# A change to a kernel

A Trainium2 kernel in Tile. Each change is traced through the code before it is run; then its result is given, and at the end why.

## The inputs

From the reference program:

~~~python
kernel_name = 'mk_xattn_ffn_d2_seqx_r8_3b5448'
~~~

The reference program's inputs, by name, type and shape:

~~~text
x: float32 [4, 256, 512]
ctx_4096: float32 [4, 1601, 512]
L0_xattn_Wq_d: float32 [512, 64]
L0_xattn_W_qk: float32 [64, 512]
L0_xattn_Wkv_d: float32 [512, 32]
L0_xattn_Wv_u: float32 [32, 512]
L0_ffn_weight_q: int32 [512, 512]
L0_ffn_scale: float32 [512, 4]
L0_ffn_zero_point: float32 [512, 4]
L0_ffn_bias: float32 [512]
L1_xattn_Wq: float32 [1536, 512]
L1_xattn_Wk: float32 [384, 512]
L1_xattn_Wv: float32 [384, 512]
L1_xattn_Wo: float32 [512, 1536]
L1_ffn_W: float32 [512, 512]
L1_ffn_b: float32 [512]
L1_ffn_A: float32 [512, 32]
L1_ffn_Bmat: float32 [32, 512]
L1_ffn_LiMEs: float32 [8, 32]
~~~

## The kernel

This version passes the check below. Parts that the changes do not touch are left out, as marked.

~~~python
import math
from contextlib import ExitStack
import concourse.bass as bass
import concourse.tile as tile
from concourse import bass_isa, mybir
from concourse._compat import with_exitstack
from concourse.masks import make_identity
F32 = mybir.dt.float32
I32 = mybir.dt.int32
AF = mybir.ActivationFunctionType
ALU = mybir.AluOpType
AX = mybir.AxisListType
P = 128
B, T, D = 4, 256, 512
S = 1601
NQ = T // P
NC = D // P
NT = B * NQ
LN_EPS = 1e-5
H0, L0 = 16, 32
LQ = 64
H1, KV, HD = 16, 4, 96
G = H1 // KV
S1 = T + S
R, E = 32, 8
LORA_SCALE = 16.0 / R
GATE_EPS = 1e-6
def splits(n, size):
    return [(a, min(size, n - a)) for a in range(0, n, size)]
@with_exitstack
def xattn_ffn_x2_kernel(
    ctx: ExitStack,
    tc: tile.TileContext,
    x: bass.AP,
    ctxT: bass.AP,
    wq_d: bass.AP,
    w_qk: bass.AP,
    wkv_d: bass.AP,
    wv_u: bass.AP,
    w0qT: bass.AP,
    scaleT: bass.AP,
    zeroT: bass.AP,
    b0: bass.AP,
    wqT: bass.AP,
    wkT: bass.AP,
    wvT: bass.AP,
    woT: bass.AP,
    w1T: bass.AP,
    b1: bass.AP,
    a_lo: bass.AP,
    b_lo: bass.AP,
    limes: bass.AP,
    limesT: bass.AP,
    out: bass.AP,
):
    nc = tc.nc
    const = ctx.enter_context(tc.tile_pool(name="const", bufs=1))
    big = ctx.enter_context(tc.tile_pool(name="big", bufs=1))
    work = ctx.enter_context(tc.tile_pool(name="work", bufs=2))
    small = ctx.enter_context(tc.tile_pool(name="small", bufs=4))
    psum = ctx.enter_context(
        tc.tile_pool(name="psum", bufs=1, space=bass.MemoryType.PSUM)
    )
    def ptile(name):
        return work.tile([P, 512], F32, tag="p", bufs=2, name=name)
# ... lines 66 to 78 stand in the diff
    held = tc.dram_tile([NT * P, D], F32, name="held")
    def load_x(b):
        for q in range(NQ):
            t = b * NQ + q
            xs[t] = work.tile([P, D], F32, tag="x", bufs=2 * NQ, name=f"x_{t}")
            nc.sync.dma_start(out=xs[t], in_=x[t * P : (t + 1) * P, :])
    def load_ctx(b):
        t = big.tile([P, NC, S], F32, tag="ctxT", name=f"ctxT_{b}")
        for c in range(NC):
# ... lines 88 to 100 stand in the diff
    wv_h = const.tile([P, H0, 33], F32, name="wv_h")
    nc.gpsimd.memset(wv_h, 0.0)
    for r in (0, 64):
        nc.sync.dma_start(
            out=wv_h[r : r + L0, :, 0:32], in_=wv_u.rearrange("l (h d) -> l h d", d=32)
        )
        nc.gpsimd.memset(wv_h[r + 32 : r + 33, :, 32:33], 1.0)
# ... lines 108 to 116 stand in the diff
        sb = ptile(f"w0_scale_{c}")
        nc.sync.dma_start(out=sb, in_=scaleT[c : c + 1, :].to_broadcast([P, D]))
        wf = w0T[:, c, :]
# ... lines 120 to 125 stand in the diff
        t = const.tile([P, k, n], F32, name=name)
        for c in range(k):
            nc.sync.dma_start(out=t[:, c, :], in_=src[c * P : (c + 1) * P, :])
# ... lines 129 to 135 stand in the diff
    nc.sync.dma_start(out=b_rows[R : R + 1, :], in_=b1)
    limesT_sb = const.tile([R, E], F32, name="limesT_sb")
    nc.sync.dma_start(out=limesT_sb, in_=limesT)
    limes_bd = const.tile([B * E, B, R], F32, name="limes_bd")
    nc.gpsimd.memset(limes_bd, 0.0)
    for b in range(B):
        nc.sync.dma_start(out=limes_bd[b * E : (b + 1) * E, b, :], in_=limes)
# ... lines 143 to 158 stand in the diff
                xn,
                xs[b * NQ + q],
                mv[:, q, 0:1],
                rstd[:, q : q + 1],
# ... lines 163 to 365 stand in the diff
                ps[:, : KV * HD],
                lhsT=src[:, c, a : a + P],
                rhs=wvT_sb[:, c, :],
# ... lines 369 to 382 stand in the diff
                ps[:HD, :w],
                lhsT=wkT_sb[:, c, kv * HD : (kv + 1) * HD],
                rhs=src[:, c, a : a + w],
# ... lines 386 to 481 stand in the diff
                ps[:R, :T],
                lhsT=a_sb[:, c, :],
                rhs=xnT[:, c, :],
# ... lines 485 to 508 stand in the diff
            lhsT=zT[:R, b * T + 1 : (b + 1) * T : 2],
            rhs=limesT_sb,
            start=True,
# ... lines 512 to 544 stand in the diff
    nc.gpsimd.partition_all_reduce(top, peak, P, bass_isa.ReduceOp.max)
    inv = small.tile([P, 2], F32, tag="inv", bufs=1, name="inv")
    nc.vector.tensor_scalar(inv, top, GATE_EPS, None, ALU.max)
    nc.vector.reciprocal(inv, inv)
    nc.vector.tensor_scalar(inv, inv, 0.5, None, ALU.mult)
    def gtile(name):
        return small.tile([P, B, E], F32, tag=name, bufs=1, name=name)
    def gcol(name):
        return small.tile([P, B], F32, tag=name, bufs=1, name=name)
    def wide(col):
        return col[:, :, None].to_broadcast([P, B, E])
    logits = gtile("logits")
    nc.vector.tensor_scalar(logits, gate[:, 0], inv[:, 0:1], None, ALU.mult)
    nc.vector.scalar_tensor_tensor(
        logits, gate[:, 1], inv[:, 1:2], logits, ALU.mult, ALU.add
    )
    lmax = gcol("lmax")
    nc.vector.tensor_reduce(lmax, logits, AX.X, ALU.max)
    nc.vector.tensor_tensor(logits, logits, wide(lmax), ALU.subtract)
    probs = gtile("probs")
    nc.scalar.activation(probs, logits, AF.Exp)
    psums = gcol("psums")
    nc.vector.tensor_reduce(psums, probs, AX.X, ALU.add)
    nc.vector.reciprocal(psums, psums)
    nc.vector.tensor_tensor(probs, probs, wide(psums), ALU.mult)
    ranked = gtile("ranked")
    for b in range(B):
        nc.vector.max(ranked[:, b, :], probs[:, b, :])
    sig = gtile("sig")
    nc.vector.tensor_tensor(
        sig, probs, ranked[:, :, 1:2].to_broadcast([P, B, E]), ALU.subtract
    )
    nc.scalar.activation(sig, sig, AF.Exp, scale=-2.0)
    nc.vector.tensor_scalar(sig, sig, 1.0, None, ALU.add)
    nc.vector.reciprocal(sig, sig)
    nc.vector.tensor_tensor(probs, probs, sig, ALU.mult)
    wsums = gcol("wsums")
    nc.vector.tensor_reduce(wsums, probs, AX.X, ALU.add)
    nc.vector.tensor_scalar(wsums, wsums, 1e-9, None, ALU.add)
    nc.vector.reciprocal(wsums, wsums)
    wts = ptile("wts")
    nc.gpsimd.memset(wts[:, :P], 0.0)
    nc.vector.tensor_tensor(
        wts[:, : B * E].rearrange("p (b e) -> p b e", b=B),
        probs,
        wide(wsums),
        ALU.mult,
    )
    ps = aux_psum("wts_tp")
    nc.tensor.transpose(ps[:, :P], wts[:, :P], ident)
    wtsT = ptile("wtsT")
    nc.vector.tensor_copy(wtsT[: B * E, :P], ps[: B * E, :P])
    mix = aux_psum("mix")
    for b in range(B):
        nc.tensor.matmul(
            mix[:R, b * P : (b + 1) * P],
            lhsT=limes_bd[:, b, :],
            rhs=wtsT[: B * E, :P],
            start=True,
            stop=True,
        )
    pairs = zT[:R, :].rearrange("r (a s) -> r a s", s=2)
    nc.vector.scalar_tensor_tensor(
        pairs,
        pairs,
        LORA_SCALE,
        mix[:R, :, None].to_broadcast([R, B * P, 2]),
        ALU.mult,
        ALU.mult,
    )
    for t in range(NT):
        ps = aux_psum(f"out_ps_{t}")
        nc.tensor.matmul(
            ps,
            lhsT=zT[:, t * P : (t + 1) * P],
            rhs=b_rows[: R + 1, :],
            start=True,
            stop=True,
        )
        y = work.tile([P, D], F32, tag="x", bufs=2 * NQ, name=f"y_{t}")
        nc.sync.dma_start(out=y, in_=held[t * P : (t + 1) * P, :])
        nc.vector.tensor_tensor(y, y, ps, ALU.add)
        nc.sync.dma_start(out=out[t * P : (t + 1) * P, :], in_=y)
def kernel(**inputs):
# ... lines 629 to 632 left out
    ins = [
        ("x", a["x"].reshape(B * T, D)),
        ("ctxT", a["ctx_4096"].transpose(0, 2, 1)),
        ("wq_d", a["L0_xattn_Wq_d"]),
        ("w_qk", a["L0_xattn_W_qk"]),
# ... lines 638 to 642 left out
        ("b0", a["L0_ffn_bias"].reshape(1, D)),
        ("wqT", a["L1_xattn_Wq"].T),
        ("wkT", a["L1_xattn_Wk"].T),
        ("wvT", a["L1_xattn_Wv"].T),
        ("woT", a["L1_xattn_Wo"].T),
        ("w1T", a["L1_ffn_W"].T),
        ("b1", a["L1_ffn_b"].reshape(1, D)),
# ... lines 650 to 655 left out
    arrays, args = {}, []
    for name, v in ins:
# ... lines 658 to 660 left out
        args.append(nc.dram_tensor(f"in_{name}", v.shape, dt, kind="ExternalInput").ap())
    args.append(nc.dram_tensor("out_0", (B * T, D), F32, kind="ExternalOutput").ap())
    with tile.TileContext(nc) as tc:
        xattn_ffn_x2_kernel(tc, *args)
    r = run_bass_kernel_spmd(nc, [arrays], core_ids=[0])
    return r.results[0]["out_0"].reshape(B, T, D)
~~~

## The check

Each version is built for the chip and then run in the instruction-level simulator with its race detector on. The run must end, and the outputs must be finite and agree with the reference within bounds. A version can fail by a data race, a semaphore race, a deadlock, NaN or inf, wrong values, a read of memory that it has not written, or a refusal by the build. The simulator fills memory that was never written with NaN and refuses most reads of bytes that still belong to an earlier tile. Tile gives a tile its slot at its first write; tiles of one tag take their slots in the order in which the code first writes them, while other ready work may be reordered; a deadlock over slots is found when the kernel is built.

## Change 1, to the kernel above

~~~diff
--- before.py
+++ after.py
@@ -66,13 +66,13 @@
     def s_psum(name):
         return psum.tile([P, 4, T], F32, tag="s", bufs=2, name=name)
     def o_psum(name):
-        return psum.tile([P, T], F32, tag="o", bufs=2, name=name)
+        return psum.tile([P, T], F32, tag="o", bufs=1, name=name)
+    def m_psum(name):
+        return psum.tile([P, 2, T], F32, tag="m", bufs=1, name=name)
     def aux_psum(name):
         return psum.tile([P, 512], F32, tag="aux", bufs=2, name=name)
     ident = const.tile([P, P], F32, name="ident")
     make_identity(nc, ident)
-    ones = const.tile([P, P], F32, name="ones")
-    nc.gpsimd.memset(ones, 1.0)
     neg_half = const.tile([P, NQ], F32, name="neg_half")
     nc.gpsimd.memset(neg_half, -0.5)
     xs = {}
@@ -88,13 +88,18 @@
             nc.sync.dma_start(out=t[:, c, :], in_=ctxT[b, c * P : (c + 1) * P, :])
         return t
     load_x(0)
-    wq_d_sb = const.tile([P, NC, LQ], F32, name="wq_d_sb")
-    nc.sync.dma_start(out=wq_d_sb, in_=wq_d.rearrange("(c p) n -> p c n", p=P))
-    w_qk_sb = const.tile([LQ, H0, 4, L0], F32, name="w_qk_sb")
+    wq_d_sb = const.tile([P, NC, 2, LQ], F32, name="wq_d_sb")
+    for r in range(2):
+        nc.sync.dma_start(
+            out=wq_d_sb[:, :, r, :], in_=wq_d.rearrange("(c p) n -> p c n", p=P)
+        )
+    w_qk_sb = const.tile([P, H0 // 2, 4, L0], F32, name="w_qk_sb")
     for r in range(4):
-        nc.sync.dma_start(
-            out=w_qk_sb[:, :, r, :], in_=w_qk.rearrange("q (h l) -> q h l", l=L0)
-        )
+        for k in range(2):
+            nc.sync.dma_start(
+                out=w_qk_sb[k * LQ : (k + 1) * LQ, :, r, :],
+                in_=w_qk.rearrange("q (k h l) -> k q h l", k=2, l=L0)[k],
+            )
     wkv_d_sb = const.tile([P, NC, L0], F32, name="wkv_d_sb")
     nc.sync.dma_start(out=wkv_d_sb, in_=wkv_d.rearrange("(c p) n -> p c n", p=P))
     first_ctx = load_ctx(0)
@@ -108,9 +113,10 @@
     b_rows = const.tile([R + 1, D], F32, name="b_rows")
     b0_sb = const.tile([P, D], F32, name="b0_sb")
     nc.sync.dma_start(out=b0_sb, in_=b0.to_broadcast([P, D]))
-    w0T = const.tile([P, NC, D], F32, name="w0T")
+    w0_held = tc.dram_tile([P, NC * D], F32, name="w0_held")
+    w0T = work.tile([P, NC, D], F32, tag="wl", bufs=1, name="w0T")
     for c in range(NC):
-        raw = work.tile([P, 512], I32, tag="S", bufs=7, name=f"w0_raw_{c}")
+        raw = work.tile([P, 512], I32, tag="S", bufs=8, name=f"w0_raw_{c}")
         nc.sync.dma_start(out=raw, in_=w0qT[c * P : (c + 1) * P, :])
         zb = ptile(f"w0_zero_{c}")
         nc.sync.dma_start(out=zb, in_=zeroT[c : c + 1, :].to_broadcast([P, D]))
@@ -120,6 +126,7 @@
         nc.vector.tensor_copy(wf, raw)
         nc.gpsimd.tensor_tensor(wf, wf, zb, ALU.subtract)
         nc.gpsimd.tensor_tensor(wf, wf, sb, ALU.mult)
+    nc.sync.dma_start(out=w0_held, in_=w0T.rearrange("p c n -> p (c n)"))
     def load_weight(src, name):
         n = src.shape[1]
         k = src.shape[0] // P
@@ -129,7 +136,6 @@
         return t
     wvT_sb = load_weight(wvT, "wvT_sb")
     wkT_sb = load_weight(wkT, "wkT_sb")
-    w1T_sb = load_weight(w1T, "w1T_sb")
     a_sb = const.tile([P, NC, R], F32, name="a_sb")
     nc.sync.dma_start(out=a_sb, in_=a_lo.rearrange("(c p) r -> p c r", p=P))
     nc.sync.dma_start(out=b_rows[0:R, :], in_=b_lo)
@@ -143,16 +149,16 @@
     zT = const.tile([R + 1, B * T], F32, name="zT")
     nc.gpsimd.memset(zT[R : R + 1, :], 1.0)
     gate = const.tile([P, 2, B, E], F32, name="gate")
-    def layernorm_T(b, name):
-        xnT = work.tile([P, NC, T], F32, tag="xnT", bufs=2, name=f"xnT_{name}")
-        mv = small.tile([P, NQ, 2], F32, tag="mv", name=f"mv_{name}")
+    def ln_normal(b, name):
+        mv = small.tile([P, NQ, 2], F32, tag="mv", bufs=2, name=f"mv_{name}")
         for q in range(NQ):
-            st = small.tile([P, 6], F32, tag="st", name=f"st_{name}_{q}")
+            st = small.tile([P, 6], F32, tag="st", bufs=2, name=f"st_{name}_{q}")
             nc.vector.bn_stats(st, xs[b * NQ + q])
             nc.vector.bn_aggr(mv[:, q, :], st)
-        rstd = small.tile([P, NQ], F32, tag="rstd", name=f"rstd_{name}")
+        rstd = small.tile([P, NQ], F32, tag="rstd", bufs=2, name=f"rstd_{name}")
         nc.vector.tensor_scalar(rstd, mv[:, :, 1], LN_EPS, None, ALU.add)
         nc.gpsimd.tensor_tensor(rstd, rstd, neg_half, ALU.pow)
+        xns = []
         for q in range(NQ):
             xn = ptile(f"xn_{name}_{q}")
             nc.vector.tensor_scalar(
@@ -163,203 +169,148 @@
                 ALU.subtract,
                 ALU.mult,
             )
+            xns.append(xn)
+        return xns
+    def ln_transposed(name, xns):
+        xnT = work.tile([P, NC, T], F32, tag="xnT", bufs=2, name=f"xnT_{name}")
+        for q in range(NQ):
             tp = aux_psum(f"xn_tp_{name}_{q}")
             for c in range(NC):
                 nc.tensor.transpose(
-                    tp[:, c * P : (c + 1) * P], xn[:, c * P : (c + 1) * P], ident
+                    tp[:, c * P : (c + 1) * P], xns[q][:, c * P : (c + 1) * P], ident
                 )
-            nc.any.tensor_copy(
-                xnT[:, :, q * P : (q + 1) * P],
-                tp.rearrange("p (c t) -> p c t", c=NC),
-            )
+            dst = xnT[:, :, q * P : (q + 1) * P]
+            src = tp.rearrange("p (c t) -> p c t", c=NC)
+            if q == 0:
+                nc.scalar.copy(dst, src)
+            else:
+                nc.vector.tensor_copy(dst, src)
         return xnT
-    def softmax_T(name, groups, scores, scale):
-        tiles = []
-        mx = work.tile([P, 2, T], F32, tag="mx", bufs=2, name=f"mx_{name}")
-        for g, n in enumerate(groups):
-            ps = scores(g)
-            st = work.tile([P, 4, T], F32, tag="S", bufs=7, name=f"S_{name}_{g}")
-            nc.scalar.copy(st[:, :n, :], ps)
-            if g == 0:
-                nc.vector.tensor_tensor(mx, st[:, 0:2, :], st[:, 2:4, :], ALU.max)
-            else:
-                for a, w in splits(n, 2):
-                    nc.vector.tensor_tensor(
-                        mx[:, :w, :], mx[:, :w, :], st[:, a : a + w, :], ALU.max
-                    )
-            tiles.append(st)
-        nc.vector.tensor_tensor(mx[:, 0, :], mx[:, 0, :], mx[:, 1, :], ALU.max)
-        tp = aux_psum(f"mxT_{name}")
-        for q in range(NQ):
-            nc.tensor.transpose(
-                tp[:, q * P : (q + 1) * P], mx[:, 0, q * P : (q + 1) * P], ident
-            )
-        m = small.tile([P, NQ], F32, tag="m", name=f"m_{name}")
-        nc.vector.tensor_reduce(
-            m, tp[:, :T].rearrange("p (q k) -> p q k", q=NQ), AX.X, ALU.max
-        )
-        tp = aux_psum(f"mB_ps_{name}")
-        for q in range(NQ):
-            nc.tensor.transpose(
-                tp[:, q * P : (q + 1) * P], m[:, q : q + 1].to_broadcast([P, P]), ident
-            )
-        mb = work.tile([P, T], F32, tag="mB", bufs=2, name=f"mB_{name}")
-        nc.vector.tensor_copy(mb, tp[:, :T])
-        for st, n in zip(tiles, groups):
-            nc.vector.tensor_tensor(
-                st[:, :n, :],
-                st[:, :n, :],
-                mb[:, None, :].to_broadcast([P, n, T]),
-                ALU.subtract,
-            )
-            nc.scalar.activation(st[:, :n, :], st[:, :n, :], AF.Exp, scale=scale)
-        return tiles
     FULL = S // P
     DUP = (FULL + 1) * P - S
     ctx_at = [t * P for t in range(FULL)] + [S - P]
     NK0 = FULL + 1
-    def l0_latents(b, cT):
+    NK1 = NK0 + NQ
+    VW = HD + 1
+    key_at = ctx_at + [S + q * P for q in range(NQ)]
+    ORDER0 = [[0, 4, 1, 5], [2, 6, 3, 7], [8, 12, 9], [10, 11]]
+    GROUPS0 = [len(o) for o in ORDER0]
+    GROUPS1 = [4, 4, 4, 3]
+    st8 = [dict() for _ in range(B)]
+    st8[0]["w0"] = w0T
+    def load_w0(b):
+        if b:
+            w = work.tile([P, NC, D], F32, tag="wl", bufs=1, name=f"w0T_{b}")
+            nc.sync.dma_start(out=w.rearrange("p c n -> p (c n)"), in_=w0_held)
+            st8[b]["w0"] = w
+    def load_w1(b):
+        w = work.tile([P, NC, D], F32, tag="wl", bufs=1, name=f"w1T_{b}")
+        nc.sync.dma_start(out=w, in_=w1T.rearrange("(c p) n -> p c n", p=P))
+        st8[b]["w1"] = w
+    def l0_latents(b):
+        cT = st8[b]["cT"]
         ps = aux_psum(f"ckv_ps_{b}")
+        for s in range(4):
+            for c in range(NC):
+                for r in range(4):
+                    t = 4 * s + r
+                    if t < NK0:
+                        nc.tensor.matmul(
+                            ps[r * L0 : (r + 1) * L0, s * P : (s + 1) * P],
+                            lhsT=wkv_d_sb[:, c, :],
+                            rhs=cT[:, c, ctx_at[t] : ctx_at[t] + P],
+                            start=(c == 0),
+                            stop=(c == NC - 1),
+                        )
         ckvT = work.tile([P, 4, P], F32, tag="ckvT", bufs=1, name=f"ckvT_{b}")
-        for r in range(4):
-            for s in range(4):
-                t = 4 * s + r
-                if t >= NK0:
-                    continue
-                for c in range(NC):
-                    nc.tensor.matmul(
-                        ps[r * L0 : (r + 1) * L0, s * P : (s + 1) * P],
-                        lhsT=wkv_d_sb[:, c, :],
-                        rhs=cT[:, c, ctx_at[t] : ctx_at[t] + P],
-                        start=(c == 0),
-                        stop=(c == NC - 1),
-                    )
         flat = ckvT.rearrange("p s k -> p (s k)")
         nc.gpsimd.memset(ckvT[:, 3, :], 0.0)
-        nc.any.tensor_copy(flat[:, : 3 * P], ps[:, : 3 * P])
-        nc.any.tensor_copy(flat[0:L0, 3 * P :], ps[0:L0, 3 * P :])
+        nc.scalar.copy(flat[:, : 3 * P], ps[:, : 3 * P])
+        nc.scalar.copy(flat[0:L0, 3 * P :], ps[0:L0, 3 * P :])
+        st8[b]["ckvT"] = ckvT
+    def l0_latents_T(b):
+        ckvT = st8[b]["ckvT"]
         ps = aux_psum(f"ckv_tp_{b}")
         for s in range(4):
             nc.tensor.transpose(ps[:, s * P : (s + 1) * P], ckvT[:, s, :], ident)
         ckv = work.tile([P, 16, 2, L0], F32, tag="ckv", bufs=1, name=f"ckv_{b}")
         nc.gpsimd.memset(ckv[:, :, 1, :], 1.0)
-        nc.any.tensor_copy(ckv[:, :, 0, :], ps.rearrange("p (t l) -> p t l", l=L0))
+        nc.scalar.copy(ckv[:, :, 0, :], ps.rearrange("p (t l) -> p t l", l=L0))
         nc.gpsimd.memset(ckv[0:DUP, FULL, :, :], 0.0)
-        return ckvT, ckv
-    def l0_attention(b, ckvT, ckv):
-        xnT = layernorm_T(b, f"a0_{b}")
+        st8[b]["ckv"] = ckv
+    def l0_query_latent(b):
+        xnT = ln_transposed(f"a0_{b}", st8[b]["xn"])
         ps = aux_psum(f"cq_ps_{b}")
         for c in range(NC):
             nc.tensor.matmul(
-                ps[:LQ, :T],
-                lhsT=wq_d_sb[:, c, :],
+                ps[:, :T],
+                lhsT=wq_d_sb[:, c, :, :].rearrange("p r n -> p (r n)"),
                 rhs=xnT[:, c, :],
                 start=(c == 0),
                 stop=(c == NC - 1),
             )
-        cqT = work.tile([LQ, T], F32, tag="cqT", bufs=1, name=f"cqT_{b}")
-        nc.any.tensor_copy(cqT, ps[:LQ, :T])
-        order = [[0, 4, 1, 5], [2, 6, 3, 7], [8, 12, 9], [10, 11]]
-        groups = [len(o) for o in order]
-        for hg in range(4):
-            qr = work.tile([P, 4, T], F32, tag="q", bufs=2, name=f"q0_{b}_{hg}")
-            for i in range(2):
-                ps = aux_psum(f"q0_ps_{b}_{hg}_{i}")
-                for j in range(2):
-                    h = hg * 4 + i * 2 + j
-                    nc.tensor.matmul(
-                        ps[:, j * T : (j + 1) * T],
-                        lhsT=w_qk_sb[:, h, :, :].rearrange("q r l -> q (r l)"),
-                        rhs=cqT,
-                        start=True,
-                        stop=True,
-                    )
-                nc.any.tensor_copy(
-                    qr[:, 2 * i : 2 * i + 2, :].rearrange("p j t -> p (j t)"), ps
-                )
-            oTs = []
-            for j in range(4):
-                h = hg * 4 + j
-                pss = {}
-                def scores(g):
-                    if g % 2 == 0:
-                        for e in (g, g + 1):
-                            pss[e] = s_psum(f"s0_{b}_{h}_{e}")
-                        for s in (2 * (g // 2), 2 * (g // 2) + 1):
-                            for r in range(4):
-                                t = 4 * s + r
-                                if t >= NK0:
-                                    continue
-                                e = g + r // 2
-                                rows = slice(r * L0, (r + 1) * L0)
-                                nc.tensor.matmul(
-                                    pss[e][:, 2 * (r % 2) + s % 2, :],
-                                    lhsT=ckvT[rows, s, :],
-                                    rhs=qr[rows, j, :],
-                                    start=True,
-                                    stop=True,
-                                )
-                    ps = pss[g]
-                    return ps[:, 0:4:2, :] if g == 3 else ps[:, : groups[g], :]
-                tiles = softmax_T(f"0_{b}_{h}", groups, scores, 1.0 / math.sqrt(L0))
-                po = o_psum(f"o0_{b}_{h}")
-                for par in range(2):
-                    run = [(e, i) for e in range(4) for i in range(groups[e])]
-                    run = [(e, i) for e, i in run if order[e][i] % 2 == par]
-                    for k, (e, i) in enumerate(run):
-                        nc.tensor.matmul(
-                            po[64 * par : 64 * par + 64, :],
-                            lhsT=ckv[:, order[e][i], :, :].rearrange("p o l -> p (o l)"),
-                            rhs=tiles[e][:, i, :],
-                            start=(k == 0),
-                            stop=(k == len(run) - 1),
-                        )
-                oT = work.tile([P, T], F32, tag="oT0", bufs=4, name=f"oT0_{b}_{h}")
-                nc.any.tensor_copy(oT, po)
-                oTs.append(oT)
-            for q in range(NQ):
-                ps = aux_psum(f"vu_ps_{b}_{hg}_{q}")
-                for j in range(4):
-                    nc.tensor.matmul(
-                        ps[:, j * 33 : (j + 1) * 33],
-                        lhsT=oTs[j][:, q * P : (q + 1) * P],
-                        rhs=wv_h[:, hg * 4 + j, :],
-                        start=True,
-                        stop=True,
-                    )
-                ov = ps[:, : 4 * 33].rearrange("p (h d) -> p h d", h=4)
-                den = small.tile([P, 4], F32, tag="den", name=f"den_{b}_{hg}_{q}")
-                nc.vector.reciprocal(den, ov[:, :, 32])
-                o = small.tile([P, 4, 32], F32, tag="o0", bufs=1, name=f"o0n_{b}_{hg}_{q}")
-                nc.vector.tensor_tensor(
-                    o, ov[:, :, 0:32], den[:, :, None].to_broadcast([P, 4, 32]), ALU.mult
-                )
-                xt = xs[b * NQ + q][:, hg * P : (hg + 1) * P]
-                nc.gpsimd.tensor_tensor(
-                    xt, xt, o.rearrange("p h d -> p (h d)"), ALU.add
-                )
-    def l0_ffn(b):
-        xnT = layernorm_T(b, f"f0_{b}")
+        cqT = work.tile([P, T], F32, tag="cqT", bufs=1, name=f"cqT_{b}")
+        nc.scalar.copy(cqT, ps[:, :T])
+        st8[b]["cqT"] = cqT
+    def l0_query(b, hg, i):
+        if i == 0:
+            st8[b]["q0", hg] = work.tile(
+                [P, 4, T], F32, tag="q", bufs=2, name=f"q0_{b}_{hg}"
+            )
+        qr = st8[b]["q0", hg]
+        ps = aux_psum(f"q0_ps_{b}_{hg}_{i}")
+        for j in range(2):
+            h = hg * 4 + i * 2 + j
+            rows = slice(h // 8 * LQ, (h // 8 + 1) * LQ)
+            nc.tensor.matmul(
+                ps[:, j * T : (j + 1) * T],
+                lhsT=w_qk_sb[rows, h % 8, :, :].rearrange("q r l -> q (r l)"),
+                rhs=st8[b]["cqT"][rows, :],
+                start=True,
+                stop=True,
+            )
+        nc.scalar.copy(qr[:, 2 * i : 2 * i + 2, :].rearrange("p j t -> p (j t)"), ps)
+    def l0_output(b, hg, q):
+        ps = aux_psum(f"vu_ps_{b}_{hg}_{q}")
+        for j in range(4):
+            nc.tensor.matmul(
+                ps[:, j * 33 : (j + 1) * 33],
+                lhsT=st8[b]["oT0", hg * 4 + j][:, q * P : (q + 1) * P],
+                rhs=wv_h[:, hg * 4 + j, :],
+                start=True,
+                stop=True,
+            )
+        ov = ps[:, : 4 * 33].rearrange("p (h d) -> p h d", h=4)
+        den = small.tile([P, 4], F32, tag="den", bufs=2, name=f"den_{b}_{hg}_{q}")
+        nc.vector.reciprocal(den, ov[:, :, 32])
+        o = small.tile([P, 4, 32], F32, tag="o0", bufs=2, name=f"o0n_{b}_{hg}_{q}")
+        nc.vector.tensor_tensor(
+            o, ov[:, :, 0:32], den[:, :, None].to_broadcast([P, 4, 32]), ALU.mult
+        )
+        xt = xs[b * NQ + q][:, hg * P : (hg + 1) * P]
+        nc.gpsimd.tensor_tensor(xt, xt, o.rearrange("p h d -> p (h d)"), ALU.add)
+    def l0_bias(b):
         for q in range(NQ):
             xt = xs[b * NQ + q]
             nc.gpsimd.tensor_tensor(xt, xt, b0_sb, ALU.add)
-            ps = aux_psum(f"f0_ps_{b}_{q}")
-            for c in range(NC):
-                nc.tensor.matmul(
-                    ps,
-                    lhsT=xnT[:, c, q * P : (q + 1) * P],
-                    rhs=w0T[:, c, :],
-                    start=(c == 0),
-                    stop=(c == NC - 1),
-                )
-            nc.vector.tensor_tensor(xt, xt, ps, ALU.add)
-    NK1 = NK0 + NQ
-    VW = HD + 1
-    def new_v(b):
+    def linear(b, q, xnT, w, name):
+        ps = aux_psum(f"{name}_{b}_{q}")
+        for c in range(NC):
+            nc.tensor.matmul(
+                ps,
+                lhsT=xnT[:, c, q * P : (q + 1) * P],
+                rhs=w[:, c, :],
+                start=(c == 0),
+                stop=(c == NC - 1),
+            )
+        xt = xs[b * NQ + q]
+        nc.vector.tensor_tensor(xt, xt, ps, ALU.add)
+    def new_values(b):
         v = work.tile([P, NK1, KV, VW], F32, tag="v", bufs=1, name=f"v_{b}")
         nc.gpsimd.memset(v[:, :, :, HD:VW], 1.0)
-        return v
-    def values(b, v, t, src, a):
+        st8[b]["v"] = v
+    def values(b, t, src, a):
+        v = st8[b]["v"]
         ps = aux_psum(f"v_ps_{b}_{t}")
         for c in range(NC):
             nc.tensor.matmul(
@@ -369,14 +320,18 @@
                 start=(c == 0),
                 stop=(c == NC - 1),
             )
-        nc.any.tensor_copy(
+        nc.scalar.copy(
             v[:, t, :, 0:HD], ps[:, : KV * HD].rearrange("p (k d) -> p k d", k=KV)
         )
         if t == FULL:
             nc.gpsimd.memset(v[0:DUP, t, :, :], 0.0)
-    def new_keys(b, kv):
-        return work.tile([HD, S1], F32, tag="kT", bufs=2, name=f"kT_{b}_{kv}")
-    def keys(b, kv, kT, src, a, w, at):
+    def ctx_values(b, t):
+        values(b, t, st8[b]["cT"], ctx_at[t])
+    def keys(b, kv, src, a, w, at):
+        if at == 0:
+            st8[b]["kT", kv] = work.tile(
+                [HD, S1], F32, tag="kT", bufs=2, name=f"kT_{b}_{kv}"
+            )
         ps = aux_psum(f"k_ps_{b}_{kv}_{at}")
         for c in range(NC):
             nc.tensor.matmul(
@@ -386,96 +341,72 @@
                 start=(c == 0),
                 stop=(c == NC - 1),
             )
-        nc.any.tensor_copy(kT[:, at : at + w], ps[:HD, :w])
-    def ctx_keys(b, kv, cT):
-        kT = new_keys(b, kv)
-        for a, w in splits(S, 512):
-            keys(b, kv, kT, cT, a, w, a)
-        return kT
-    def l1_attention(b, cT, v, kTs):
-        xnT = layernorm_T(b, f"a1_{b}")
-        for q in range(NQ):
-            values(b, v, NK0 + q, xnT, q * P)
-        key_at = ctx_at + [S + q * P for q in range(NQ)]
-        groups = [4, 4, 4, 3]
-        for kv in range(KV):
-            wq = work.tile([P, NC, G * HD], F32, tag="wq", bufs=1, name=f"wq_{b}_{kv}")
-            nc.sync.dma_start(
-                out=wq,
-                in_=wqT.rearrange("(c p) n -> p c n", p=P)[
-                    :, :, kv * G * HD : (kv + 1) * G * HD
-                ],
-            )
-            wo = work.tile([HD, G, D], F32, tag="wo", bufs=1, name=f"wo_{b}_{kv}")
-            nc.sync.dma_start(
-                out=wo,
-                in_=woT[kv * G * HD : (kv + 1) * G * HD, :].rearrange(
-                    "(g d) n -> d g n", d=HD
-                ),
-            )
-            kT = kTs[kv] if kv < len(kTs) else ctx_keys(b, kv, cT)
-            keys(b, kv, kT, xnT, 0, T, S)
-            qT = work.tile([HD, G, T], F32, tag="q", bufs=2, name=f"q1_{b}_{kv}")
-            for i in range(G // 2):
-                ps = aux_psum(f"q1_ps_{b}_{kv}_{i}")
-                for j in range(2):
-                    g = 2 * i + j
-                    for c in range(NC):
-                        nc.tensor.matmul(
-                            ps[:HD, j * T : (j + 1) * T],
-                            lhsT=wq[:, c, g * HD : (g + 1) * HD],
-                            rhs=xnT[:, c, :],
-                            start=(c == 0),
-                            stop=(c == NC - 1),
-                        )
-                nc.any.tensor_copy(
-                    qT[:, 2 * i : 2 * i + 2, :].rearrange("p j t -> p (j t)"),
-                    ps[:HD, :],
+        nc.scalar.copy(st8[b]["kT", kv][:, at : at + w], ps[:HD, :w])
+    def ctx_keys(b, kv, a, w):
+        keys(b, kv, st8[b]["cT"], a, w, a)
+    def load_wq(b, kv):
+        wq = work.tile([P, NC, G * HD], F32, tag="wq", bufs=1, name=f"wq_{b}_{kv}")
+        nc.sync.dma_start(
+            out=wq,
+            in_=wqT.rearrange("(c p) n -> p c n", p=P)[
+                :, :, kv * G * HD : (kv + 1) * G * HD
+            ],
+        )
+        st8[b]["wq"] = wq
+    def load_wo(b, kv):
+        wo = work.tile([HD, G, D], F32, tag="wo", bufs=1, name=f"wo_{b}_{kv}")
+        nc.sync.dma_start(
+            out=wo,
+            in_=woT[kv * G * HD : (kv + 1) * G * HD, :].rearrange(
+                "(g d) n -> d g n", d=HD
+            ),
+        )
+        st8[b]["wo"] = wo
+    def l1_query(b, kv, i):
+        if i == 0:
+            st8[b]["q1", kv] = work.tile(
+                [HD, G, T], F32, tag="q", bufs=2, name=f"q1_{b}_{kv}"
+            )
+        qT = st8[b]["q1", kv]
+        ps = aux_psum(f"q1_ps_{b}_{kv}_{i}")
+        for j in range(2):
+            g = 2 * i + j
+            for c in range(NC):
+                nc.tensor.matmul(
+                    ps[:HD, j * T : (j + 1) * T],
+                    lhsT=st8[b]["wq"][:, c, g * HD : (g + 1) * HD],
+                    rhs=st8[b]["xnT1"][:, c, :],
+                    start=(c == 0),
+                    stop=(c == NC - 1),
                 )
-            oT = work.tile([HD, G, T], F32, tag="oT1", bufs=1, name=f"oT1_{b}_{kv}")
-            for g in range(G):
-                name = f"1_{b}_{kv}_{g}"
-                def scores(e):
-                    ps = s_psum(f"s{name}_{e}")
-                    for i in range(groups[e]):
-                        a = key_at[4 * e + i]
-                        nc.tensor.matmul(
-                            ps[:, i, :],
-                            lhsT=kT[:, a : a + P],
-                            rhs=qT[:, g, :],
-                            start=True,
-                            stop=True,
-                        )
-                    return ps[:, : groups[e], :]
-                tiles = softmax_T(name, groups, scores, 1.0 / math.sqrt(HD))
-                po = o_psum(f"o{name}")
-                for t in range(NK1):
-                    nc.tensor.matmul(
-                        po[:VW, :],
-                        lhsT=v[:, t, kv, :],
-                        rhs=tiles[t // 4][:, t % 4, :],
-                        start=(t == 0),
-                        stop=(t == NK1 - 1),
-                    )
-                rr = small.tile([P, T], F32, tag="rr", bufs=1, name=f"rr{name}")
-                nc.vector.reciprocal(rr[HD:VW, :], po[HD:VW, :])
-                rb = small.tile([HD, T], F32, tag="rb", bufs=1, name=f"rb{name}")
-                nc.gpsimd.partition_broadcast(rb, rr[HD:VW, :], HD)
-                nc.vector.tensor_tensor(oT[:, g, :], po[:HD, :], rb, ALU.mult)
-            for q in range(NQ):
-                ps = aux_psum(f"wo_ps_{b}_{kv}_{q}")
-                for g in range(G):
-                    nc.tensor.matmul(
-                        ps,
-                        lhsT=oT[:, g, q * P : (q + 1) * P],
-                        rhs=wo[:, g, :],
-                        start=(g == 0),
-                        stop=(g == G - 1),
-                    )
-                xt = xs[b * NQ + q]
-                nc.vector.tensor_tensor(xt, xt, ps, ALU.add)
-    def l1_ffn(b):
-        xnT = layernorm_T(b, f"f1_{b}")
+        nc.scalar.copy(
+            qT[:, 2 * i : 2 * i + 2, :].rearrange("p j t -> p (j t)"), ps[:HD, :]
+        )
+        if i == 1 and kv + 1 < KV:
+            load_wq(b, kv + 1)
+    def l1_normalise(b, kv):
+        oT, sums = st8[b]["oT1", kv], st8[b]["sums", kv]
+        nc.vector.reciprocal(sums, sums)
+        for g in range(G):
+            rb = small.tile([HD, T], F32, tag="rb", bufs=1, name=f"rb_{b}_{kv}_{g}")
+            nc.gpsimd.partition_broadcast(rb, sums[32 * g : 32 * g + 1, :], HD)
+            nc.gpsimd.tensor_tensor(oT[:, g, :], oT[:, g, :], rb, ALU.mult)
+    def l1_output(b, kv, q):
+        ps = aux_psum(f"wo_ps_{b}_{kv}_{q}")
+        for g in range(G):
+            nc.tensor.matmul(
+                ps,
+                lhsT=st8[b]["oT1", kv][:, g, q * P : (q + 1) * P],
+                rhs=st8[b]["wo"][:, g, :],
+                start=(g == 0),
+                stop=(g == G - 1),
+            )
+        xt = xs[b * NQ + q]
+        nc.vector.tensor_tensor(xt, xt, ps, ALU.add)
+        if q == 1 and kv + 1 < KV:
+            load_wo(b, kv + 1)
+    def l1_gate(b):
+        xnT = st8[b]["xnTf"]
         ps = aux_psum(f"z_ps_{b}")
         for c in range(NC):
             nc.tensor.matmul(
@@ -485,24 +416,25 @@
                 start=(c == 0),
                 stop=(c == NC - 1),
             )
-        nc.any.tensor_copy(zT[:R, b * T : (b + 1) * T], ps[:R, :T])
+        nc.scalar.copy(zT[:R, b * T : (b + 1) * T], ps[:R, :T])
         ps = aux_psum(f"g_ps_{b}")
         for c in range(NC):
             nc.tensor.matmul(
                 ps[:, :E],
                 lhsT=xnT[:, c, 1:T:2],
-                rhs=w1T_sb[:, c, :E],
+                rhs=st8[b]["w1"][:, c, :E],
                 start=(c == 0),
                 stop=False,
             )
         nc.tensor.matmul(
             ps[:, :E],
-            lhsT=ones[R : R + 1, :],
+            lhsT=zT[R : R + 1, 0:P],
             rhs=b_rows[R : R + 1, :E],
             start=False,
             stop=True,
         )
         nc.vector.tensor_copy(gate[:, 0, b, :], ps[:, :E])
+    def l1_gate_delta(b):
         ps = aux_psum(f"d_ps_{b}")
         nc.tensor.matmul(
             ps[:, :E],
@@ -512,33 +444,310 @@
             stop=True,
         )
         nc.vector.tensor_copy(gate[:, 1, b, :], ps[:, :E])
-        for q in range(NQ):
-            ps = aux_psum(f"f1_ps_{b}_{q}")
-            for c in range(NC):
+    def hold(b):
+        for t in range(b * NQ, (b + 1) * NQ):
+            nc.sync.dma_start(out=held[t * P : (t + 1) * P, :], in_=xs[t])
+    class Head:
+        def copy(self, g, ps):
+            n = self.groups[g]
+            t = work.tile([P, 4, T], F32, tag="S", bufs=8, name=f"S{self.name}_{g}")
+            nc.scalar.copy(t[:, :n, :], ps)
+            self.tiles.append(t)
+        def maxima(self, g):
+            n, t = self.groups[g], self.tiles[g]
+            if g == 0:
+                self.mx = work.tile([P, 2, T], F32, tag="mx", bufs=2, name=f"mx{self.name}")
+                nc.vector.tensor_tensor(self.mx, t[:, 0:2, :], t[:, 2:4, :], ALU.max)
+                return
+            for a, w in splits(n, 2):
+                nc.vector.tensor_tensor(
+                    self.mx[:, :w, :], self.mx[:, :w, :], t[:, a : a + w, :], ALU.max
+                )
+        def last_maximum(self):
+            mx = self.mx
+            nc.vector.tensor_tensor(mx[:, 0, :], mx[:, 0, :], mx[:, 1, :], ALU.max)
+        def max_over_keys(self):
+            self.mp = m_psum(f"m_ps{self.name}")
+            for q in range(NQ):
+                nc.tensor.transpose(
+                    self.mp[:, 0, q * P : (q + 1) * P],
+                    self.mx[:, 0, q * P : (q + 1) * P],
+                    ident,
+                )
+            self.m = small.tile([P, NQ], F32, tag="m", bufs=2, name=f"m{self.name}")
+            nc.vector.tensor_reduce(
+                self.m,
+                self.mp[:, 0, :].rearrange("p (q k) -> p q k", q=NQ),
+                AX.X,
+                ALU.max,
+            )
+        def spread_max(self):
+            for q in range(NQ):
+                nc.tensor.transpose(
+                    self.mp[:, 1, q * P : (q + 1) * P],
+                    self.m[:, q : q + 1].to_broadcast([P, P]),
+                    ident,
+                )
+            self.mb = work.tile([P, T], F32, tag="mB", bufs=2, name=f"mB{self.name}")
+            nc.vector.tensor_copy(self.mb, self.mp[:, 1, :])
+        def subtract(self, g):
+            n, t = self.groups[g], self.tiles[g]
+            nc.vector.tensor_tensor(
+                t[:, :n, :],
+                t[:, :n, :],
+                self.mb[:, None, :].to_broadcast([P, n, T]),
+                ALU.subtract,
+            )
+        def weights(self, g):
+            n, t = self.groups[g], self.tiles[g]
+            nc.scalar.activation(t[:, :n, :], t[:, :n, :], AF.Exp, scale=self.scale)
+    class Head0(Head):
+        layer, groups, scale = 0, GROUPS0, 1.0 / math.sqrt(L0)
+        steps = [[0, 1], [2, 3]]
+        def __init__(self, b, h):
+            self.b, self.h, self.name, self.tiles = b, h, f"0_{b}_{h}", []
+        def scores(self, step):
+            pss = [s_psum(f"s{self.name}_{g}") for g in self.steps[step]]
+            qr = st8[self.b]["q0", self.h // 4]
+            for s in (2 * step, 2 * step + 1):
+                for r in range(4):
+                    if 4 * s + r < NK0:
+                        rows = slice(r * L0, (r + 1) * L0)
+                        nc.tensor.matmul(
+                            pss[r // 2][:, 2 * (r % 2) + s % 2, :],
+                            lhsT=st8[self.b]["ckvT"][rows, s, :],
+                            rhs=qr[rows, self.h % 4, :],
+                            start=True,
+                            stop=True,
+                        )
+            for g, ps in zip(self.steps[step], pss):
+                self.copy(g, ps[:, 0:4:2, :] if g == 3 else ps[:, : self.groups[g], :])
+        def product(self):
+            po = o_psum(f"o{self.name}")
+            run = [(t, g, i) for g, o in enumerate(ORDER0) for i, t in enumerate(o)]
+            halves = [[r for r in run if r[0] % 2 == par] for par in range(2)]
+            for k in range(len(halves[0])):
+                for par in range(2):
+                    if k < len(halves[par]):
+                        t, g, i = halves[par][k]
+                        nc.tensor.matmul(
+                            po[64 * par : 64 * par + 64, :],
+                            lhsT=st8[self.b]["ckv"][:, t, :, :].rearrange("p o l -> p (o l)"),
+                            rhs=self.tiles[g][:, i, :],
+                            start=(k == 0),
+                            stop=(k == len(halves[par]) - 1),
+                        )
+            oT = work.tile([P, T], F32, tag="oT0", bufs=4, name=f"oT0{self.name}")
+            nc.scalar.copy(oT, po)
+            st8[self.b]["oT0", self.h] = oT
+    class Head1(Head):
+        layer, groups, scale = 1, GROUPS1, 1.0 / math.sqrt(HD)
+        steps = [[0], [1], [2], [3]]
+        def __init__(self, b, h):
+            self.b, self.h, self.name, self.tiles = b, h, f"1_{b}_{h}", []
+            self.kv, self.g = h // G, h % G
+        def scores(self, step):
+            ps = s_psum(f"s{self.name}_{step}")
+            for i in range(self.groups[step]):
+                a = key_at[4 * step + i]
                 nc.tensor.matmul(
-                    ps,
-                    lhsT=xnT[:, c, q * P : (q + 1) * P],
-                    rhs=w1T_sb[:, c, :],
-                    start=(c == 0),
-                    stop=(c == NC - 1),
+                    ps[:, i, :],
+                    lhsT=st8[self.b]["kT", self.kv][:, a : a + P],
+                    rhs=st8[self.b]["q1", self.kv][:, self.g, :],
+                    start=True,
+                    stop=True,
                 )
-            xt = xs[b * NQ + q]
-            nc.vector.tensor_tensor(xt, xt, ps, ALU.add)
-    for b in range(B):
+            self.copy(step, ps[:, : self.groups[step], :])
+        def product(self):
+            b, kv, g = self.b, self.kv, self.g
+            if g == 0:
+                st8[b]["oT1", kv] = work.tile(
+                    [HD, G, T], F32, tag="oT1", bufs=2, name=f"oT1_{b}_{kv}"
+                )
+                sums = work.tile([P, T], F32, tag="sums", bufs=2, name=f"sums_{b}_{kv}")
+                nc.gpsimd.memset(sums, 1.0)
+                st8[b]["sums", kv] = sums
+            po = o_psum(f"o{self.name}")
+            for t in range(NK1):
+                nc.tensor.matmul(
+                    po[:VW, :],
+                    lhsT=st8[b]["v"][:, t, kv, :],
+                    rhs=self.tiles[t // 4][:, t % 4, :],
+                    start=(t == 0),
+                    stop=(t == NK1 - 1),
+                )
+            nc.scalar.copy(st8[b]["oT1", kv][:, g, :], po[:HD, :])
+            nc.scalar.copy(st8[b]["sums", kv][32 * g : 32 * g + 1, :], po[HD:VW, :])
+    queue = []
+    now = [0]
+    def later(us, first, last, what, *args):
+        queue.append((us, first, last, what, args))
+    def fill(us):
+        k = 0
+        while k < len(queue):
+            cost, first, last, what, args = queue[k]
+            if last <= now[0] or (us > 0 and first <= now[0]):
+                us -= cost
+                queue.pop(k)
+                what(*args)
+            else:
+                k += 1
+    def slot(cur, nxt, before, after):
+        ready = []
+        def more(n):
+            while nxt is not None and len(ready) < n and nxt.steps_done < len(nxt.steps):
+                nxt.scores(nxt.steps_done)
+                ready.extend(nxt.steps[nxt.steps_done])
+                nxt.steps_done += 1
+        more(2)
+        cur.maxima(3)
+        cur.last_maximum()
+        cur.max_over_keys()
+        if nxt is not None:
+            nxt.maxima(0)
+        if cur.layer == 1:
+            more(3)
+        cur.spread_max()
+        cur.subtract(0)
+        cur.weights(0)
+        if nxt is None or nxt.layer == 1:
+            more(4)
+            fill(before)
+        else:
+            fill(before)
+            more(4)
+        cur.subtract(1)
+        cur.weights(1)
+        if nxt is not None:
+            nxt.maxima(1)
+        cur.subtract(2)
+        cur.weights(2)
+        cur.subtract(3)
+        cur.weights(3)
+        if nxt is not None:
+            nxt.maxima(2)
+        cur.product()
+        fill(after)
+        now[0] += 1
+    Head.steps_done = 0
+    def first_scores(head):
+        while head.steps_done < len(head.steps):
+            head.scores(head.steps_done)
+            head.steps_done += 1
+        for g in range(3):
+            head.maxima(g)
+    def load(b):
         if b:
             load_x(b)
-        cT = load_ctx(b) if b else first_ctx
-        ckvT, ckv = l0_latents(b, cT)
-        l0_attention(b, ckvT, ckv)
-        v = new_v(b)
-        for t in range(NK0):
-            values(b, v, t, cT, ctx_at[t])
-        kTs = [ctx_keys(b, kv, cT) for kv in range(2)]
-        l0_ffn(b)
-        l1_attention(b, cT, v, kTs)
-        l1_ffn(b)
-        for t in range(b * NQ, (b + 1) * NQ):
-            nc.sync.dma_start(out=held[t * P : (t + 1) * P, :], in_=xs[t])
+        st8[b]["cT"] = load_ctx(b) if b else first_ctx
+    def l0_norm(b):
+        st8[b]["xn"] = ln_normal(b, f"a0_{b}")
+    def f1_norm(b):
+        st8[b]["xnf"] = ln_normal(b, f"f1_{b}")
+    def f1_norm_T(b):
+        st8[b]["xnTf"] = ln_transposed(f"f1_{b}", st8[b]["xnf"])
+    def f1_linear(b, q):
+        linear(b, q, st8[b]["xnTf"], st8[b]["w1"], "f1")
+        if q == NQ - 1:
+            hold(b)
+    def queue_start(b, s):
+        later(0.1, s - 4, s - 4, l0_norm, b)
+        later(2.0, s - 3, s - 3, l0_latents, b)
+        later(0.5, s - 3, s - 3, l0_latents_T, b)
+        later(2.5, s - 3, s - 3, l0_query_latent, b)
+        for i in range(2):
+            later(0.9, s - 2, s - 2, l0_query, b, 0, i)
+    for_k = splits(S, 512)
+    engines = {getattr(mybir.EngineType, e) for e in ("PE", "Activation", "DVE", "Pool")}
+    with tc.manual_schedule(engines=engines):
+        load(0)
+        queue_start(0, 0)
+        fill(0)
+        first_scores_of = Head0(0, 0)
+        first_scores(first_scores_of)
+        heads = [Head0(0, h) for h in range(H0)]
+        heads[0] = first_scores_of
+        for b in range(B):
+            s0 = now[0]
+            new_values(b)
+            load_wq(b, 0)
+            load_wo(b, 0)
+            later(0.0, s0 + 8, s0 + 8, load_w0, b)
+            for hg in range(1, 4):
+                for i in range(2):
+                    later(0.9, s0 + 4 * hg - 3 + i, s0 + 4 * hg - 2, l0_query, b, hg, i)
+            for hg in range(4):
+                for q in range(NQ):
+                    s = s0 + 4 * hg + 4
+                    later(0.9, s, s + q if hg < 3 else 10**9, l0_output, b, hg, q)
+            for a, w in for_k:
+                later(4 * w / 600, s0, s0 + H0, ctx_keys, b, 0, a, w)
+            for t in range(NK0):
+                later(2.6, s0, s0 + 10**6, ctx_values, b, t)
+            for a, w in for_k:
+                later(4 * w / 600, s0, s0 + 10**6, ctx_keys, b, 1, a, w)
+            for h in range(H0):
+                slot(heads[h], heads[h + 1] if h + 1 < H0 else None, 2.2, 0)
+            for q in range(NQ):
+                l0_output(b, 3, q)
+            queue[:] = [e for e in queue if e[3] is not l0_output]
+            l0_bias(b)
+            fill(5)
+            xns = ln_normal(b, f"f0_{b}")
+            fill(6)
+            xnT = ln_transposed(f"f0_{b}", xns)
+            fill(2)
+            for q in range(NQ):
+                linear(b, q, xnT, st8[b]["w0"], "f0")
+            load_w1(b)
+            fill(2)
+            xns = ln_normal(b, f"a1_{b}")
+            fill(9)
+            st8[b]["xnT1"] = xnT1 = ln_transposed(f"a1_{b}", xns)
+            fill(2)
+            for i in range(2):
+                l1_query(b, 0, i)
+            keys(b, 0, xnT1, 0, T, S)
+            heads = [Head1(b, h) for h in range(H1)]
+            for q in range(NQ):
+                values(b, NK0 + q, xnT1, q * P)
+            for e in [e for e in queue if e[3] in (ctx_values, ctx_keys)]:
+                queue.remove(e)
+                e[3](*e[4])
+            first_scores(heads[0])
+            s0 = now[0]
+            for kv in range(1, KV):
+                s = s0 + 4 * kv
+                later(1.8, s - 4, s - 2, keys, b, kv, xnT1, 0, T, S) if kv == 1 else None
+                for i in range(2):
+                    later(3.5, s - 4, s - 2, l1_query, b, kv, i)
+                if kv + 1 < KV:
+                    for a, w in for_k:
+                        later(4 * w / 600, s, s + 2, ctx_keys, b, kv + 1, a, w)
+                    later(1.8, s, s + 2, keys, b, kv + 1, xnT1, 0, T, S)
+            for kv in range(KV):
+                s = s0 + 4 * kv + 4
+                later(0.1, s, s, l1_normalise, b, kv)
+                for q in range(NQ):
+                    later(3.5, s + 1, s + 2, l1_output, b, kv, q)
+            s = s0 + H1
+            if b + 1 < B:
+                later(0.0, s - 6, s - 6, load, b + 1)
+                queue_start(b + 1, s)
+            later(0.1, s + 2, s + 3, f1_norm, b)
+            later(1.0, s + 3, s + 4, f1_norm_T, b)
+            later(2.5, s + 4, s + 5, l1_gate, b)
+            later(0.3, s + 5, s + 6, l1_gate_delta, b)
+            for q in range(NQ):
+                later(3.5, s + 5, s + 6, f1_linear, b, q)
+            following = [Head0(b + 1, h) for h in range(H0)] if b + 1 < B else []
+            line = heads + following
+            for h in range(H1):
+                slot(line[h], line[h + 1] if h + 1 < len(line) else None, 4.5, 0)
+            heads = following
+        while queue:
+            fill(10)
+            now[0] += 1
     peak = small.tile([P, 2], F32, tag="peak", bufs=1, name="peak")
     nc.vector.tensor_reduce(peak, gate, AX.XY, ALU.max, apply_absolute_value=True)
     top = small.tile([P, 2], F32, tag="top", bufs=1, name="top")
~~~

### Trace

1. The diff, hunk by hunk.
 - PSUM pools: tag "o" goes from 2 to 1, new tag "m" `[P, 2, T]` with 1, and `ones` goes.
 - `wq_d_sb` is doubled on its free side; `w_qk_sb` is split over two 64-partition halves.
 - `w0T` moves to work tag "wl" (1 buffer) with a DRAM copy `w0_held`; tag "S" has 8; const `w1T_sb` goes.
 - Layernorm is split in two; `softmax_T` becomes the class `Head`.
 - Latents, queries, outputs, keys and values become functions over `st8`.
 - `l1_normalise` uses new `sums` and two "oT1".
 - `l1_gate` takes its ones row from `zT`.
 - New queue: `later`, `fill`, `slot`, all under `tc.manual_schedule(engines=...)` for PE, Activation, DVE and Pool.

2. PSUM banks. "s" is 4·256·4 = 4096 bytes, 2 banks, times 2 = 4. "o" takes 1, "m" 2·256·4 = 2048 bytes takes 1, "aux" 2. The total is 8, which is all of them. It fits.

3. SBUF growth per partition: `wq_d_sb` +1 KiB, `w_qk_sb` -4, `w1T_sb` -8, `ones` -0.5, "S" +4, "oT1" +4, `sums` +2, "o0" +0.5, "rr" -1. `w0T` only changes pool. The net is about -2 KiB, so no space failure follows.

4. Do row tiles of `Head0.scores` share a bank? The write is `pss[r // 2][:, 2 * (r % 2) + s % 2, :]`. For r = 0, 1, 2, 3 the banks are (tile 0, bank 0), (0, 1), (1, 0), (1, 1). The Trainium skill's PSUM page warns of different row tiles in one bank; here each r owns one. In step 1, t = 8, 12, 9 fill slots 0, 1, 2 of g = 2, as `ORDER0[2]` says; t = 10, 11 fill slots 0 and 2 of g = 3, read as `ps[:, 0:4:2, :]`. Closed.

5. Do interleaved groups clear each other's written bits? In `product` the halves write `po[64 * par : 64 * par + 64, :]`, which are disjoint quadrants. In `l0_latents` the four r groups lie in four quadrants, and s advances only after c = 3. The PSUM page gives a zero region of bank × written quadrants, so no open group is cleared.

6. New operands. `w_qk_sb[rows, h % 8]` with rows 0:64 for h < 8 and 64:128 after matches the load `"q (k h l) -> k q h l"`. `cqT` has 128 rows because the lhsT holds the 64 columns twice. `zT[R : R + 1, 0:P]` comes from the memset to 1.0 and shares partition 32 with `b_rows[R : R + 1]`. `sums` is fully memset before rows 0, 32, 64, 96 are copied. All have writers.

7. Tag "S", 8 slots: cur holds 4, nxt reaches 4 with `more(4)`, and `cur.product()` is the last reader of cur's before the next slot's `more(2)`. This closes. "mx": nxt's first write follows `cur.max_over_keys()`. "m" is fully read by the `mb` copy before the next head.

8. Tags "q", "kT", "ctxT". `q0_{b+1}_0` is written at s-2 in the slot of `q1_b_2`, whose last scores are in slot s0+10. `ctx_keys(b, 3)` has last = s0+10 and stands in the queue ahead of `load` with s-6 = s0+10, so the old context is read first. `kT_b_3` is written from s0+8; head 7's scores were in slot s0+6. These hold.

9. Tags "wl" and "wo". `load_w0(b+1)` runs at s0+8, after `f1_linear(b)` whose last is s+6. `load_wo(b+1, 0)` is called before `l1_output(b, 3, q)` at s+1 and s+2, but only the DMA waits; those outputs need `wo_b_3`, already loaded, and SP is not in `engines`. No cycle here.

10. Tag "oT0", `bufs=4`. Head h of layer 0 writes its tile in slot s0+h by `nc.scalar.copy(oT, po)`. Head 4 writes the fifth tile in slot s0+4, so both `l0_output(b, 0, q)` calls must be issued before that product. They are queued with `later(0.9, s, s + q ...)`, s = s0+4: q = 0 is forced in slot 4, q = 1 only in slot 5. Does the budget always bring q = 1 forward?

11. Batch 0, slot 4: `fill(2.2)`. Entries ahead: `load_w0` has first 8; hg = 1 queries are gone; hg = 2 starts at 5. q = 0 leaves 1.3, and q = 1 runs since us > 0 and first = 4. Batch 0 is safe. The later hg = 1, 2 in batch 0 reach the same result: at slot 8 only the zero-cost `load_w0` comes first.

12. Batch 1. Its s0 equals the s of the previous layer 1, as `now[0]` does not move between. Leftover entries stand ahead in the queue. Slot s+1: `l1_output(0, 3, 0)` costs 3.5. Slot s+2: `l1_output(0, 3, 1)` again 3.5, then both forced queries. Slot s+3: `f1_norm` leaves 2.1, `f1_norm_T` 1.1; `l1_gate` has first s+4. Slot s+4: `l1_gate` sees us = 2.2, runs, and leaves -0.3. Then `l0_output(1, 0, 0)` is forced by last = s+4. `l0_output(1, 0, 1)` has last = s+5 and us is negative, so it stays. The closing `fill(after)` is `fill(0)` with now still s+4, and also skips it.

13. Consequence. In slot s+4 the Activation copy into head 4's `oT` needs the slot of head 0's `oT0`, whose last reader is `l0_output(1, 0, 1)` on PE in slot s+5. Can PE reach that matmul with Activation stopped? In slot s+5 PE does head 6's step 0 scores (two free "s" tiles), the transposes of head 5, then the fill: `l1_gate_delta` takes one "aux" tile, `f1_linear(0, 0)` takes the other (1.9 - 3.5 = -1.6). Then `vu_ps` for q = 1 needs a third "aux".

14. Both earlier "aux" tiles are released by DVE: `nc.vector.tensor_copy(gate[:, 1, b, :], ...)` and `tensor_tensor(xt, xt, ps, ALU.add)`. In DVE order these follow `nxt.maxima(0)` of head 6, which reads an S tile copied by Activation after the blocked `oT` copy. The cycle is Activation `oT` copy → PE `vu_ps` q = 1 → DVE aux readers → DVE `maxima(0)` → Activation S copy → `oT` copy. It rests on `manual_schedule` keeping the named engines in written order, which its name and the hand-made slots show; its body is not printed. The other tiles that were checked do not relieve it.

15. Forecast. Banks, space, operands and data flow close. The one fault is the four-slot "oT0" tag against the late q = 1 output in batches 1 to 3; it depends on no timing, only on the queue arithmetic, and is met when the kernel is built. If the scheduler were free to move PE work ahead, it could vanish, which is the remaining doubt.

Verdict before the run: it deadlocks (chance of passing: 20 in 100).

### Result

The version deadlocked.

~~~text
DeadlockException: Deadlock detected!
Tile x_4_5655 (needed by I-5656, InstDMACopy from kernel.py::84) is waiting for a slot of tag 'x' of pool 'work' (bufs=4); all of that tag's slots are held by x_0_80, x_1_82, x_2_2680, x_3_2682.
Tile w0T_1_3911 (needed by I-3912, InstDMACopy from kernel.py::204) is waiting for a slot of tag 'wl' of pool 'work' (bufs=1); all of that tag's slots are held by w1T_0_1626.
Tile ctxT_2_5659 (needed by I-5660, InstDMACopy from kernel.py::88) is waiting for a slot of tag 'ctxT' of pool 'big' (bufs=1); all of that tag's slots are held by ctxT_1_2684.
Tile wq_1_1_4651 (needed by I-4652, InstDMACopy from kernel.py::349) is waiting for a slot of tag 'wq' of pool 'work' (bufs=1); all of that tag's slots are held by wq_1_0_3211.
Tile wo_1_1_5287 (needed by I-5288, InstDMACopy from kernel.py::358) is waiting for a slot of tag 'wo' of pool 'work' (bufs=1); all of that tag's slots are held by wo_1_0_3213.
Tile oT00_1_4_3640 (needed by I-3641, InstTensorCopy from kernel.py::541) is waiting for a slot of tag 'oT0' of pool 'work' (bufs=4); all of that tag's slots are held by oT00_1_0_3299, oT00_1_1_3371, oT00_1_2_3452, oT00_1_3_3551.
Tile vu_ps_1_0_1_3680 (needed by I-3681, InstMatmult from kernel.py::276) is waiting for a slot of tag 'aux' of pool 'psum' (bufs=2); all of that tag's slots are held by d_ps_0_3671, f1_0_0_3674.
If the tiles on a line above must be live at the same time, raise bufs= for their tag or give some of them another tag.
  line 872, in kernel: with tile.TileContext(nc) as tc:
~~~

## Trying a fix

Steps 10 to 14 found this. `oT00_1_4` waits on `oT00_1_0` to `oT00_1_3`, whose pending reader `vu_ps_1_0_1` waits on `d_ps_0` and `f1_0_0`. The deadline `s + q` must become `s`, so both outputs precede head 4's product.

~~~diff
--- before.py
+++ after.py
@@ -680,5 +680,5 @@
                 for q in range(NQ):
                     s = s0 + 4 * hg + 4
-                    later(0.9, s, s + q if hg < 3 else 10**9, l0_output, b, hg, q)
+                    later(0.9, s, s if hg < 3 else 10**9, l0_output, b, hg, q)
             for a, w in for_k:
                 later(4 * w / 600, s0, s0 + H0, ctx_keys, b, 0, a, w)
~~~

Both outputs of groups 0 to 2 are now forced in the fill before the product that reuses their four `oT0` slots, whatever budget is left. Group 3 is still drained by the direct calls. No tile or byte is added; `den` and `o0` have two buffers and `aux` readers directly follow their matmuls. Later slots of "q", "kT", "wl" and "x" recount without a cycle. What remains is a fault in batches 1 to 3 that the deadlock hid. Chance of passing: 88 in 100.

The patched version gave wrong values.

~~~text
output 0 (4, 256, 512): relative error 4.496e-01 (under 2e-2 is asked for); farthest at (0, 33, 314): -1.5317825078964233 for -7.3734331130981445
~~~

### A second try, on top of the first

The deadlock is gone: the first try's cause held, and a value fault that it hid now shows. The message puts the farthest element at (0, 33, 314), already in batch 0. Before the change, `l0_ffn` called `layernorm_T(b, f"f0_{b}")` and only then added `b0_sb` to `xt`, so the bias entered the residual but not the norm. The change calls `l0_bias(b)` after the last `l0_output` and before `ln_normal(b, f"f0_{b}")`. `bn_stats` and the normalising `tensor_scalar` then both read x plus bias, in every batch, and the wrong activations pass into layer 1 and the gate. The repair must leave the norm its input without the bias, yet add the bias before the a1 norm. Moving the call directly behind the f0 norm does both; the other three norms have no such addition before them.

~~~diff
--- before.py
+++ after.py
@@ -692,7 +692,7 @@
                 l0_output(b, 3, q)
             queue[:] = [e for e in queue if e[3] is not l0_output]
-            l0_bias(b)
             fill(5)
             xns = ln_normal(b, f"f0_{b}")
+            l0_bias(b)
             fill(6)
             xnT = ln_transposed(f"f0_{b}", xns)
~~~

The f0 norm now reads the same residual as in the passing kernel, and `linear` still adds onto the biased one. No tile is added. On Pool the bias additions follow the `rstd` power and wait for DVE to finish reading `xs`; DVE waits for nothing later on Pool, so no cycle arises. Recounting heads, groups, key offsets, weight loads and queue deadlines shows no other value change. The remaining risk is a second value fault that one error figure cannot separate. Chance of passing: 88 in 100.

The patched version passed the check.

The run confirms both moves together in the simulator, not on a chip. The patch cures both faults and keeps the change. It gives up the second output's extra slot of delay and the bias add's place before the norm; raising "oT0" bufs was another place for the first. The first try expected what remains to be in batches 1 to 3; the value fault was in every batch, batch 0 included. "The other three norms have no such addition" is false: the a1 and f1 norms rightly follow it. "DVE waits for nothing later on Pool" is false: `linear`'s add waits for the bias.

## Why change 1 failed

Two rules decide the case. The last reader of a rotating tile has to be issued before the write that reuses its slot, unless its engine can reach it while that write waits. This comes from the code and the message. The original kernel had the same four "oT0" slots, but issued the `vu_ps` matmuls straight after each four heads.

The second rule comes from the arithmetic: the f0 norm has to read the residual as it stood before `b0_sb` is added to it, while the a1 and f1 norms read it with that bias. `l0_ffn` kept that order by calling `layernorm_T` first.

On a chip. The build stops while the instructions are being ordered, so no program exists and nothing reaches a chip.

The trace in hindsight. The forecast of a deadlock was right, and by the real cause. Steps 12 to 14 decided it; the budgets -0.3 and -1.6 recount correctly and the message names the same tiles.

Step 15 is false in "The one fault" and "data flow close". With the deadlock cured, the first try gave wrong values; with the bias call also moved behind the f0 norm, the patched version passed.

Step 10 is false in "must be issued before that product": a later issue stalls only if PE cannot reach it, as step 13 then tests.

Step 14 guessed that `manual_schedule` keeps the written order; the result supports this.

To carry over. When a budgeted queue moves the last reader of a rotating tile, compute its latest slot in a later batch with leftover work ahead of it, and compare that with the write that reuses the tile. Also compare each split-out helper's place with the old order, such as a bias add against a layernorm.
